# A change to a kernel

A Trainium2 kernel in raw Bass. Each change is traced through the code before it is run; then its result is given, and at the end why.

## The inputs

From the reference program:

~~~python
kernel_name = 'mk_prb_d1_jaxref_r4_515a58'
~~~

The reference program's inputs, by name, type and shape:

~~~text
L0_attn_hidden_states: float32 [1, 2048, 512]
L0_attn_w_qkv: float32 [1536, 512]
L0_attn_w_o: float32 [512, 512]
L0_ffn_gate_W_packed: int32 [4096, 256]
L0_ffn_gate_scales: float32 [4096, 16]
L0_ffn_up_W_packed: int32 [4096, 256]
L0_ffn_up_scales: float32 [4096, 16]
L0_ffn_down_W_packed: int32 [512, 2048]
L0_ffn_down_scales: float32 [512, 128]
~~~

## The kernel

This version passes the check below. Parts that the changes do not touch are left out, as marked.

~~~python
import numpy as np
import concourse.bass as bass
from concourse import mybir
from contextlib import ExitStack
F32 = mybir.dt.float32
F32R = mybir.dt.float32r
BF16 = mybir.dt.bfloat16
F16 = mybir.dt.float16
I32 = mybir.dt.int32
ALU = mybir.AluOpType
ACT = mybir.ActivationFunctionType
AX = mybir.AxisListType
P = 128
S = 2048
H = 512
NH = 16
D = H // NH
MLP = 4096
KT = H // P
TT = S // P
W = 512
TC = S // W
# ... lines 23 to 25 left out
SCALE = 1.0 / float(np.sqrt(np.float32(D)))
def mm3(nc, out, w_hi, w_lo, x_hi, x_lo, first, last):
    nc.tensor.matmul(out, w_hi, x_hi, start=first, stop=False)
    nc.tensor.matmul(out, w_hi, x_lo, start=False, stop=False)
    return nc.tensor.matmul(out, w_lo, x_hi, start=False, stop=last)
def norm_and_project(nc, x, wqkv_t, qk_scratch, v_scratch, xn_lo_scratch, xn_hi, xn_lo):
# ... lines 32 to 34 left out
    UNITS = UNITS_QK + TT
    SLOTS = 4
    with ExitStack() as ctx:
        def sb(name, shape, dt):
            return ctx.enter_context(nc.sbuf_tensor(name, shape, dt))
        def sem(name):
            return ctx.enter_context(nc.semaphore(name))
# ... lines 42 to 45 left out
        ident = sb("ident1", [P, P], F32)
# ... lines 47 to 54 left out
        pt = ctx.enter_context(nc.psum_tensor("pt", [P, 2, W], F32))
        pj = ctx.enter_context(nc.psum_tensor("pj", [P, SLOTS, W], F32))
# ... lines 57 to 74 left out
        block = ctx.enter_context(nc.Block())
        @block.sync
        def _(sp):
# ... lines 78 to 87 left out
            for u in range(UNITS):
                sp.wait_ge(hi_made, u + 1)
                if u < UNITS_QK:
                    sp.wait_ge(lo_made, u + 1)
                    ot, tc = divmod(u, TC)
                    rows = slice((ot % KT) * P, (ot % KT + 1) * P)
                    for part, tile in ((0, out_hi), (1, out_lo)):
                        sp.dma_start(qk_scratch[ot // KT, part, rows, tc * W:(tc + 1) * W],
# ... lines 96 to 107 left out
        def _(pool):
            nc.gpsimd.memset(ident[:, :], 0.0).then_inc(ident_made, 1)
            pool.wait_ge(ident_made, 1)
            nc.gpsimd.affine_select(out=ident[:, :], in_=ident[:, :], compare_op=ALU.not_equal, fill=1.0,
                                    base=0, pattern=[[-1, P]], channel_multiplier=1).then_inc(ident_made, 1)
        @block.scalar
        def _(act):
            def root(i):
                act.wait_ge(stats_made, (2 * PER + 1) * (i + 1))
                cols = slice(i * PER, (i + 1) * PER)
                nc.scalar.activation(std[:, cols], var_eps[:, cols], ACT.Sqrt).then_inc(std_made, 1)
            root(0)
            for i in range(LOADS):
                if i + 1 < LOADS:
                    root(i + 1)
                if i > 0:
                    act.wait_ge(w_loaded[i - 1], 16)
                    nc.scalar.activation(w_hi[:, :, (i - 1) * H:i * H], w_sb[:, :, (i - 1) * H:i * H],
                                         ACT.Copy).then_inc(w_hi_made, 1)
                for tt in range(i * PER, (i + 1) * PER):
                    act.wait_ge(transposed, tt + 1)
                    nc.scalar.activation(xn_hi[:, :, tt * P:(tt + 1) * P],
                                         pt[:, tt % 2, :].rearrange("p (k t) -> p k t", k=KT),
                                         ACT.Copy).then_inc(xn_hi_made, 1)
            for u in range(UNITS):
                act.wait_ge(projected, u + 1)
                if u < UNITS_QK:
                    if u >= SLOTS:
                        act.wait_ge(stored[u % SLOTS], 32 * (u // SLOTS))
                    nc.scalar.activation(out_hi[:, u % SLOTS, :], pj[:, u % SLOTS, :],
                                         ACT.Copy).then_inc(hi_made, 1)
                else:
# ... lines 140 to 142 left out
                    nc.scalar.activation(out_v[:, tt % 2, :], pj[:, u % SLOTS, :], ACT.Copy).then_inc(hi_made, 1)
        @block.vector
        def _(dve):
            def norm(i):
                n = (2 * PER + 1) * i
                cols = slice(i * PER, (i + 1) * PER)
                dve.wait_ge(x_loaded[i], 16)
                for tt in range(i * PER, (i + 1) * PER):
                    nc.vector.bn_stats(stats[:, tt, :], x_sb[:, tt, :]).then_inc(stats_made, 1)
                for k, tt in enumerate(range(i * PER, (i + 1) * PER)):
                    dve.wait_ge(stats_made, n + PER + k)
                    nc.vector.bn_aggr(mean_var[:, tt, :], stats[:, tt, :]).then_inc(stats_made, 1)
                dve.wait_ge(stats_made, n + 2 * PER)
                nc.vector.tensor_scalar(var_eps[:, cols], mean_var[:, cols, 1], EPS, None,
                                        ALU.add).then_inc(stats_made, 1)
                dve.wait_ge(std_made, i + 1)
                nc.vector.reciprocal(rstd[:, cols], std[:, cols]).then_inc(rstd_made, 1)
                dve.wait_ge(rstd_made, i + 1)
                for tt in range(i * PER, (i + 1) * PER):
                    nc.vector.tensor_scalar(x_sb[:, tt, :], x_sb[:, tt, :], mean_var[:, tt, 0:1],
                                            rstd[:, tt:tt + 1], ALU.subtract, ALU.mult).then_inc(xn_made, 1)
            norm(0)
            for i in range(LOADS):
                if i + 1 < LOADS:
                    norm(i + 1)
                if i > 0:
                    dve.wait_ge(w_hi_made, i)
                    cols = slice((i - 1) * H, i * H)
                    nc.vector.tensor_tensor(w_lo[:, :, cols], w_sb[:, :, cols], w_hi[:, :, cols].bitcast(F32),
                                            ALU.subtract).then_inc(w_lo_made, 1)
                for tt in range(i * PER, (i + 1) * PER):
                    dve.wait_ge(xn_hi_made, tt + 1)
                    cols = slice(tt * P, (tt + 1) * P)
                    nc.vector.tensor_tensor(xn_lo[:, :, cols],
                                            pt[:, tt % 2, :].rearrange("p (k t) -> p k t", k=KT),
                                            xn_hi[:, :, cols].bitcast(F32), ALU.subtract).then_inc(xn_lo_made, 1)
            for u in range(UNITS_QK):
                dve.wait_ge(hi_made, u + 1)
                nc.vector.tensor_tensor(out_lo[:, u % SLOTS, :], pj[:, u % SLOTS, :],
                                        out_hi[:, u % SLOTS, :].bitcast(F32), ALU.subtract).then_inc(lo_made, 1)
        @block.tensor
        def _(pe):
            pe.wait_ge(ident_made, 2)
            for tt in range(TT):
                pe.wait_ge(xn_made, tt + 1)
                if tt >= 2:
                    pe.wait_ge(xn_lo_made, tt - 1)
                for kt in range(KT):
                    par, half = divmod(kt, 2)
                    first = 2 * P * half + par
                    last = nc.tensor.transpose(pt[:, tt % 2, kt * P:(kt + 1) * P],
                                               x_sb[:, tt, first:first + 2 * P - 1:2], ident[:, :])
                last.then_inc(transposed, 1)
            pe.wait_ge(xn_lo_made, TT)
            for u in range(UNITS):
                if u % (KT * TC) == 0:
                    pe.wait_ge(w_lo_made, u // (KT * TC) + 1)
                if u >= SLOTS:
                    if u - SLOTS < UNITS_QK:
                        pe.wait_ge(lo_made, u - SLOTS + 1)
                    else:
                        pe.wait_ge(hi_made, u - SLOTS + 1)
                for kt in range(KT):
                    if u < UNITS_QK:
                        ot, tc = divmod(u, TC)
                        o, t = slice(ot * P, (ot + 1) * P), slice(tc * W, (tc + 1) * W)
                        last = mm3(nc, pj[:, u % SLOTS, :], w_hi[:, kt, o], w_lo[:, kt, o],
                                   xn_hi[:, kt, t], xn_lo[:, kt, t], kt == 0, kt == KT - 1)
                    else:
                        tt = u - UNITS_QK
                        o, t = slice(2 * H, 3 * H), slice(tt * P, (tt + 1) * P)
                        last = mm3(nc, pj[:, u % SLOTS, :], xn_hi[:, kt, t], xn_lo[:, kt, t],
                                   w_hi[:, kt, o], w_lo[:, kt, o], kt == 0, kt == KT - 1)
                last.then_inc(projected, 1)
def attention(nc, qk_scratch, v_scratch, sum_scratch, rsum_scratch, wo_t, wo_sb, attn_t):
    PAIRS = NH // 2
    PB = 2
# ... lines 220 to 231 stand in the diff
    UNITS = [(a, i, b, min(W, P * (i + 1) - b * W))
             for r in range(TC) for i in range(4 * r, 4 * r + 4) for b in range(r + 1) for a in range(2)]
    NU = len(UNITS)
    UNITS_TO = [sum(1 for a, i, b, w in UNITS if i < 4 * r + 4) for r in range(TC)]
# ... lines 236 to 266 stand in the diff
        def sem(name):
            return ctx.enter_context(nc.semaphore(name))
# ... lines 269 to 275 stand in the diff
        compact = sb("compact", [P, 2 * S // P], F32)
        rcompact = sb("rcompact", [P, 2 * S // P], F32)
        max_part = sb("max_part", [P, 2, TT, TC], F32)
        row_max = sb("row_max", [P, 2, TT], F32)
        rest1 = sb("rest1", [P, 2, TT], F32)
        rest2 = sb("rest2", [P, 2, TT], F32)
        max_cols = sb("max_cols", [P, 2, TT, D], BF16)
        ident = sb("ident_bf", [P, P], BF16)
# ... lines 284 to 292 stand in the diff
        qk_loaded = [[sem(f"qk_loaded{i}{a}") for a in range(2)] for i in range(PB)]
        v_loaded = [sem(f"v_loaded{i}") for i in range(PB)]
        scored = sem("scored")
        maxed = sem("maxed")
        row_maxed = sem("row_maxed")
        split_step = sem("split_step")
        max_split = sem("max_split")
        max_turned = sem("max_turned")
        max_rows = sem("max_rows")
        st_ready = sem("st_ready")
        exp_done = sem("exp_done")
        pv_done = sem("pv_done")
        o_copied = sem("o_copied")
        o_stored = [sem(f"o_stored{i}") for i in range(2)]
        sums_loaded = sem("sums_loaded")
        sums_inverted = sem("sums_inverted")
        rsums_out = sem("rsums_out")
        rows_loaded = sem("rows_loaded")
        normalised = sem("normalised")
        inverted = sem("inverted")
        divided = sem("divided")
        wo_loaded = sem("wo_loaded")
        block = ctx.enter_context(nc.Block())
        NC = 4
        NF = 2 * 2 * PB + PB
# ... lines 318 to 325 stand in the diff
                for strip, (q_part, k_part) in enumerate(((0, 0), (0, 1), (1, 0))):
                    to = slice(strip * D, (strip + 1) * D)
                    sp.dma_start(q_stack[p % PB][a][to, :].bitcast(F32),
                                 qk_scratch[0, q_part, rows, :]).then_inc(qk_loaded[p % PB][a], 16)
                    sp.dma_start(k_stack[p % PB][a][to, :].bitcast(F32),
                                 qk_scratch[1, k_part, rows, :]).then_inc(qk_loaded[p % PB][a], 16)
        def load_v(sp, p):
            for a in range(2):
                sp.dma_start(v_stack[p % PB][:, :, a, 0:D],
                             v_scratch[:, 2 * p + a, :].rearrange("(t p) d -> p t d", p=P)
                             ).then_inc(v_loaded[p % PB], 16)
        @block.sync
        def _(sp):
            load_pair(sp, 0)
            load_v(sp, 0)
            load_pair(sp, 1)
            load_v(sp, 1)
            sp.dma_start(wo_sb[:, :, :], wo_t.rearrange("(k p) o -> p k o", p=P)).then_inc(wo_loaded, 16)
            def store_chunk(p, qc):
                c = p * TC + qc
                sp.wait_ge(o_copied, c + 1)
                for a in range(2):
                    rows = 2 * a * D
                    sp.dma_start(attn_rows(p, a, qc), o_sb[rows:rows + D, c % 2, :]).then_inc(o_stored[c % 2], 16)
                    sp.dma_start(sum_scratch[2 * p + a:2 * p + a + 1, qc * W:(qc + 1) * W],
                                 o_sb[rows + D:rows + ONE, c % 2, :]).then_inc(o_stored[c % 2], 16)
            def load_sums(p):
                for stored in o_stored:
                    sp.wait_ge(stored, 64 * (p + 1) * (TC // 2))
                if p:
                    sp.wait_ge(sums_inverted, p)
                sp.dma_start(compact[:, :], sum_scratch[2 * p:2 * p + 2, :].rearrange("h (a b) -> (h a) b", b=2 * S // P)
                             ).then_inc(sums_loaded, 16)
            def load_reciprocals(p):
                sp.wait_ge(sums_inverted, p + 1)
                sp.dma_start(rsum_scratch[2 * p:2 * p + 2, :].rearrange("h (a b) -> (h a) b", b=2 * S // P),
                             rcompact[:, :]).then_inc(rsums_out, 16)
                sp.wait_ge(rsums_out, 16 * (p + 1))
                if p >= 2:
                    sp.wait_ge(normalised, TC * (p - 1))
                for a in range(2):
                    rows = (2 * (p % 2) + a) * D
                    sp.dma_start(rsum_rows[rows:rows + D, :],
# ... lines 369 to 384 stand in the diff
        def _(pool):
            nc.gpsimd.memset(ident[:, :], 0.0).then_inc(consts, 1)
            nc.gpsimd.memset(score_mask[:, :], 0.0).then_inc(consts, 1)
            nc.gpsimd.memset(mask_k[:, :], 0.0).then_inc(consts, 1)
            nc.gpsimd.memset(max_cols[:, :, :, :], 0.0).then_inc(consts, 1)
            pool.wait_ge(consts, NC)
            nc.gpsimd.affine_select(out=ident[:, :], in_=ident[:, :], compare_op=ALU.not_equal, fill=1.0,
                                    base=0, pattern=[[-1, P]], channel_multiplier=1).then_inc(consts, 1)
            nc.gpsimd.affine_select(out=score_mask[:, W - P:], in_=score_mask[:, W - P:], compare_op=ALU.is_ge,
                                    fill=MASKED, base=0, pattern=[[-1, P]], channel_multiplier=1).then_inc(consts, 1)
            nc.gpsimd.affine_select(out=mask_k[:, :], in_=mask_k[:, :], compare_op=ALU.is_ge, fill=MASKED,
                                    base=0, pattern=[[1, P]], channel_multiplier=-1).then_inc(consts, 1)
            pool.wait_ge(consts, NC + 3)
            n = 0
            for i in range(PB):
                for k in k_stack[i]:
                    nc.gpsimd.memset(k[ROWS:P, :].bitcast(F32), 0.0).then_inc(filled, 1)
                    pool.wait_ge(filled, n + 1)
                    nc.gpsimd.memset(k[ROWS:ROWS + 3, :].bitcast(F32), -1.0).then_inc(filled, 1)
                    pool.wait_ge(filled, n + 2)
                    n += 2
                nc.gpsimd.memset(v_stack[i][:, :, :, D:VW], 1.0).then_inc(filled, 1)
                n += 1
                pool.wait_ge(filled, n)
            def split(p, r, before):
                n = p * TC + r
                tiles = slice(4 * r, 4 * r + 4)
                pool.wait_ge(row_maxed, n + 1)
                if before:
                    pool.wait_ge(normalised, before)
                if p:
                    pool.wait_ge(max_turned, turn_index[p - 1, r, 1] + 1)
                nc.gpsimd.tensor_copy(max_cols[:, :, tiles, 0], row_max[:, :, tiles]).then_inc(split_step, 1)
                pool.wait_ge(split_step, 4 * n + 1)
                nc.gpsimd.tensor_tensor(rest1[:, :, tiles], row_max[:, :, tiles], max_cols[:, :, tiles, 0],
                                        ALU.subtract).then_inc(split_step, 1)
                pool.wait_ge(split_step, 4 * n + 2)
                nc.gpsimd.tensor_copy(max_cols[:, :, tiles, 1], rest1[:, :, tiles]).then_inc(split_step, 1)
                pool.wait_ge(split_step, 4 * n + 3)
                nc.gpsimd.tensor_tensor(rest2[:, :, tiles], rest1[:, :, tiles], max_cols[:, :, tiles, 1],
                                        ALU.subtract).then_inc(split_step, 1)
                pool.wait_ge(split_step, 4 * n + 4)
                nc.gpsimd.tensor_copy(max_cols[:, :, tiles, 2], rest2[:, :, tiles]).then_inc(max_split, 1)
            def normalise(p, qc, before):
                rows = slice(2 * (p % 2) * D, (2 * (p % 2) + 2) * D)
                here = attn_t[rows, (p // 2) * S + qc * W:(p // 2) * S + (qc + 1) * W]
                pool.wait_ge(rows_loaded, 32 * (p + 1))
                pool.wait_ge(max_split, before)
                if p * TC + qc:
                    pool.wait_ge(normalised, p * TC + qc)
# ... lines 435 to 485 stand in the diff
                part = max_part[:, a, i, b:b + 1]
                dve.wait_ge(scored, n + 1)
                if b == i // 4:
# ... lines 489 to 499 stand in the diff
                if p:
                    dve.wait_ge(max_split, (p - 1) * TC + r + 1)
                nc.vector.reduce_max(row_max[:, :, tiles], max_part[:, :, tiles, 0:r + 1], AX.X).then_inc(row_maxed, 1)
            def invert_sums(p):
                dve.wait_ge(sums_loaded, 16 * (p + 1))
                if p:
# ... lines 506 to 621 stand in the diff
    CHUNKS = MLP // CN
    PAIR = 2
    ROUND = PAIR * TC
    NB = 8
    REP = P // NB
    GELU_A = 0.044715
    GELU_B = 0.7978845608028654
    CODE_SCALE = float(2 ** 14)
    with ExitStack() as ctx:
        acc = acc[:, :].rearrange("p (k t) -> p k t", k=KT)
        def sb(name, shape, dt):
            return ctx.enter_context(nc.sbuf_tensor(name, shape, dt))
        def sem(name):
            return ctx.enter_context(nc.semaphore(name))
        packed = [sb("packed", [P, 3, W], I32)[:, :, :], wo_sb[:, 0:3, :].bitcast(I32)]
        scales = [sb(f"scales{i}", [P, 2, W], F32) for i in range(2)]
        down_scales = [sb("down_scales", [P, W], F32)[:, :], wo_sb[:, 3, :]]
        high = sb("high", [P, W], I32)
        pair = sb("pair", [P, W], I32)
        magnitude = sb("magnitude", [P, W], I32)
        weight = sb("weight", [P, 2, W], F32)
        w_hi = [sb(f"w_hi{i}", [P, 3, 2, W], F32R) for i in range(2)]
        w_lo = [sb(f"w_lo{i}", [P, 3, 2, W], F32R) for i in range(2)]
        gate = sb("gate", [P, 2, W], F32)
        poly = sb("poly", [P, 2, W], F32)
        inter = sb("inter", [P, 2, W], F32)
        i_hi = sb("i_hi", [P, 2, 2, W], F32R)
        i_lo = sb("i_lo", [P, 2, 2, W], F32R)
        p_gate = ctx.enter_context(nc.psum_tensor("p_gate", [P, 2, W], F32))
        p_up = ctx.enter_context(nc.psum_tensor("p_up", [P, 2, W], F32))
        p_out = ctx.enter_context(nc.psum_tensor("p_out", [P, KT, W], F32))
        xt_slots = [gate, poly, inter, scales[1]]
        def xt_slot(tc, half):
            return xt_slots[2 * (tc % 2) + half][:, :, :]
        def wo_banks(tc, half):
            return p_out[:, 2 * half:2 * half + 2, :] if tc % 2 else (p_gate, p_up)[half][:, :, :]
        xt_loaded = [sem(f"xt_loaded{tc}") for tc in range(TC)]
        xn_lo_loaded = sem("xn_lo_loaded")
        wo_projected = sem("wo_projected")
        wo_added = sem("wo_added")
        loaded = [sem(f"ffn_loaded{i}") for i in range(2)]
        unpacked = sem("unpacked")
        weight_hi = sem("weight_hi")
        weight_lo = sem("weight_lo")
        gate_done = sem("gate_done")
        up_done = sem("up_done")
        down_done = sem("down_done")
        gate_out = sem("gate_out")
        poly_done = sem("poly_done")
        pool_turns = sem("pool_turns")
        tanh_done = sem("tanh_done")
        gelu_done = sem("gelu_done")
        inter_done = sem("inter_done")
        i_hi_done = sem("i_hi_done")
        i_lo_done = sem("i_lo_done")
        added = sem("added")
        out_stored = sem("out_stored")
        block = ctx.enter_context(nc.Block())
        def load_chunk(sp, c, par):
            cols = bass.ds(c * CN, CN)
            for m, pk in enumerate((gate_p, up_p)):
                sp.dma_start(packed[par][:, m, :].rearrange("p (k n) -> p k n", k=2),
                             pk[:, cols].rearrange("(k p) n -> p k n", p=P)).then_inc(loaded[par], 16)
            sp.dma_start(packed[par][:, 2, :], down_p[bass.ds(c * P, P), :]).then_inc(loaded[par], 16)
            for b in range(NB):
                rows = slice(b * REP, (b + 1) * REP)
                sp.dma_start(scales[par][rows, :, :].rearrange("p m (k n) -> p m k n", k=2),
                             gate_up_s[:, :, b, cols].partition_broadcast(REP)).then_inc(loaded[par], 16)
                sp.dma_start(down_scales[par][rows, :], down_s[bass.ds(c * NB + b, 1), :].rearrange("a h -> (a h)")
                             .partition_broadcast(REP)).then_inc(loaded[par], 16)
        LOADED = 16 * (3 + 2 * NB)
        @block.sync
        def _(sp):
            load_chunk(sp, 0, 0)
            for tc in range(TC):
                for half in range(2):
                    if tc >= 2:
                        sp.wait_ge(wo_added, 2 * (tc - 2) + half + 1)
                    rows = slice(half * 2 * P, (half + 1) * 2 * P)
                    sp.dma_start(xt_slot(tc, half), x_t[rows, tc * W:(tc + 1) * W]
# ... lines 702 to 707 left out
            def round_(i, last):
                for half in range(PAIR):
                    c = PAIR * i + half
                    if not last:
# ... lines 712 to 729 left out
        def _(act):
            def hi_weights(c, par, m, first=False):
                act.wait_ge(unpacked, 7 * (3 * c + m + 1))
                if not first:
                    act.wait_ge(*((up_done, (c - 1) * TC + 1) if m < 2 else (down_done, (c - 1) * TC + 2)))
                nc.scalar.activation(w_hi[par][:, m, :, :], weight[:, :, :], ACT.Copy,
                                     scale=CODE_SCALE).then_inc(weight_hi, 1)
            def elementwise(n, buf):
                act.wait_ge(gate_done, n + 1)
                act.wait_ge(gelu_done, n + 1)
                nc.scalar.activation(gate[:, :, :], p_gate[:, :, :], ACT.Copy).then_inc(gate_out, 1)
# ... lines 741 to 746 left out
                nc.scalar.activation(i_hi[:, buf, :, :], inter[:, :, :], ACT.Copy).then_inc(i_hi_done, 1)
# ... lines 748 to 754 left out
            for m in range(3):
                hi_weights(0, 0, m, first=True)
# ... lines 757 to 760 left out
        def _(pool):
            def elementwise(n):
                pool.wait_ge(gate_out, 2 * n + 4)
                pool.sem_inc(pool_turns, 1)
                nc.gpsimd.tensor_scalar(poly[:, :, :], poly[:, :, :], GELU_A, 1.0, ALU.mult,
                                        ALU.add).then_inc(poly_done, 1)
                pool.wait_ge(poly_done, 2 * n + 1)
                nc.gpsimd.tensor_tensor(poly[:, :, :], poly[:, :, :], gate[:, :, :], ALU.mult).then_inc(poly_done, 1)
# ... lines 769 to 774 left out
        def _(dve):
            def unpack(c, par, m, loads, first=False):
# ... lines 777 to 781 left out
                if not (first and m == 0):
# ... lines 783 to 800 left out
                nc.vector.tensor_tensor(weight[:, :, :], codes, sc, ALU.mult).then_inc(unpacked, 1)
            def lo_weights(c, par, m):
                dve.wait_ge(weight_hi, 3 * c + m + 1)
                nc.vector.scalar_tensor_tensor(w_lo[par][:, m, :, :], weight[:, :, :], CODE_SCALE,
                                               w_hi[par][:, m, :, :].bitcast(F32), ALU.mult,
                                               ALU.subtract).then_inc(weight_lo, 1)
            def elementwise(n, buf):
                dve.wait_ge(tanh_done, n + 1)
                nc.vector.scalar_tensor_tensor(inter[:, :, :], inter[:, :, :], 1.0, gate[:, :, :],
                                               ALU.add, ALU.mult).then_inc(gelu_done, 1)
                dve.wait_ge(gelu_done, n + 2)
                dve.wait_ge(up_done, n + 2)
                nc.vector.scalar_tensor_tensor(inter[:, :, :], inter[:, :, :], 0.5, p_up[:, :, :],
                                               ALU.mult, ALU.mult).then_inc(inter_done, 1)
# ... lines 815 to 832 left out
            for tc in range(TC):
                if tc < 3:
                    unpack(0, 0, tc, 1, first=True)
# ... lines 836 to 844 left out
        def _(pe):
            def gate_and_up(i, j, n):
                par = j // TC % 2
                tokens = slice((j % TC) * W, (j % TC + 1) * W)
                for m, bank, free, done in ((0, p_gate, gate_out, gate_done), (1, p_up, inter_done, up_done)):
# ... lines 850 to 852 left out
                    for nt in range(2):
                        for kt in range(KT):
                            rows = slice((kt % 2) * CN + nt * P, (kt % 2) * CN + (nt + 1) * P)
                            last = mm3(nc, bank[:, nt, :], w_hi[par][:, m, kt // 2, rows],
                                       w_lo[par][:, m, kt // 2, rows], xn_hi[:, kt, tokens], xn_lo[:, kt, tokens],
                                       kt == 0, kt == KT - 1)
                    last.then_inc(done, 1)
            def down(i, j, n):
# ... lines 861 to 865 left out
                for ot in range(KT):
                    for nt in range(2):
                        last = mm3(nc, p_out[:, ot, :], w_hi[par][:, 2, nt, ot * P:(ot + 1) * P],
                                   w_lo[par][:, 2, nt, ot * P:(ot + 1) * P], i_hi[:, j % 2, nt, :],
                                   i_lo[:, j % 2, nt, :], nt == 0, nt == 1)
                last.then_inc(down_done, 1)
# ... lines 872 to 879 left out
            for tc in range(TC):
                for half in range(2):
                    if tc >= 2:
                        pe.wait_ge(wo_added, 2 * (tc - 2) + half + 1)
                    for i in range(2):
                        ot = 2 * half + i
                        for g in range(KT):
                            last = nc.tensor.matmul(wo_banks(tc, half)[:, i, :], wo_sb[:, g, ot * P:(ot + 1) * P],
                                                    acc[:, g, tc * W:(tc + 1) * W], start=g == 0, stop=g == KT - 1)
                last.then_inc(wo_projected, 1)
# ... lines 890 to 894 left out
def layer(nc, x, x_t, wqkv_t, wo_t, gate_p, up_p, gate_up_s, down_p, down_s, out_t):
    qk_scratch = nc.dram_tensor("qk_scratch", (2, 2, H, S), F32).ap()
    v_scratch = nc.dram_tensor("v_scratch", (S, NH, D), F32).ap()
# ... lines 898 to 900 left out
    with nc.sbuf_tensor("xn_hi", [P, KT, S], F32R) as xn_hi:
        with nc.sbuf_tensor("xn_lo_made", [P, KT, S], F32R) as xn_lo:
            norm_and_project(nc, x, wqkv_t, qk_scratch, v_scratch, xn_lo_scratch, xn_hi, xn_lo)
        with (nc.sbuf_tensor("acc", [P, KT * S], F32) as acc,
              nc.sbuf_tensor("wo_sb", [P, KT, H], F32) as wo_sb):
            attention(nc, qk_scratch, v_scratch, sum_scratch, rsum_scratch, wo_t, wo_sb, acc)
            with nc.sbuf_tensor("xn_lo", [P, KT, S], F32R) as xn_lo:
                project_and_feed_forward(nc, x_t, xn_lo_scratch, gate_p, up_p, gate_up_s, down_p, down_s,
                                         xn_hi, xn_lo, wo_sb, acc, out_t)
def kernel(**inputs):
# ... lines 911 to 914 left out
    a = {k[3:]: _np.asarray(v) for k, v in inputs.items()}
# ... lines 916 to 932 left out
    for name, v in laid.items():
        v = _np.ascontiguousarray(v)
        arrays[f"in_{name}"] = v
        args.append(nc.dram_tensor(f"in_{name}", v.shape, _mybir.dt.from_np(v.dtype), kind="ExternalInput").ap())
    args.append(nc.dram_tensor("out_t", (H, S), _mybir.dt.float32, kind="ExternalOutput").ap())
# ... lines 938 to 940 left out
~~~

## The check

Each version is built for the chip and then run in the instruction-level simulator with its race detector on. The run must end, and the outputs must be finite and agree with the reference within bounds. A version can fail by a data race, a semaphore race, a deadlock, NaN or inf, wrong values, a read of memory that it has not written, or a refusal by the build. The simulator fills memory that was never written with NaN and refuses most reads of bytes that still belong to an earlier tile.

## Change 1, to the kernel above

~~~diff
--- before.py
+++ after.py
@@ -220,12 +220,21 @@
     ROWS = 3 * D
     VW = 2 * D
     ONE = D + 1
-    E_BUFS = 4
-    LEAD = 2
+    GS = 4
+    LEAD = 4
+    PH = 1
+    ST_BUFS = 3
+    E_BUFS = 16
+    S_BUFS = 4
+    UNITS_GROUP = 8
+    UNITS_FIRST = 12
+    UNITS_AHEAD = 56
+    TURN_LEAD = 1
     STEPS = [(qc, kt, max(0, kt * P - qc * W)) for qc in range(TC) for kt in range(4 * qc + 4)]
     NS = len(STEPS)
     NSTEP = PAIRS * NS
-    ND = NSTEP // 2
+    NG = NSTEP // GS
+    PIECES = 2 // PH
     CHUNK_END = {s: STEPS[s][0] for s in range(NS) if s + 1 == NS or STEPS[s + 1][0] != STEPS[s][0]}
     CHUNK_START = [next(s for s in range(NS) if STEPS[s][0] == qc) for qc in range(TC)]
     DIAG = [kt >= 4 * qc for qc, kt, _ in STEPS]
@@ -236,31 +245,31 @@
     NUNIT = PAIRS * NU
     MASKED_UNITS = [n for n in range(NUNIT) if UNITS[n % NU][2] == UNITS[n % NU][1] // 4]
     FIRST = UNITS_TO[1]
-    DOUBLES_AHEAD = 12
     unit_end, done = [], FIRST
-    for d in range(ND):
-        done = min(NUNIT, max(done + 4, min(done + 6, 4 * (d + 1) + 4 * DOUBLES_AHEAD)))
+    for k in range(NG):
+        done = min(NUNIT, max(done + UNITS_GROUP, min(done + UNITS_FIRST, UNITS_GROUP * (k + 1) + UNITS_AHEAD)))
         unit_end.append(done)
-    def units_of(d):
-        return list(range(unit_end[d - 1] if d else FIRST, unit_end[d]))
-    def doubles_with_batch(p, r):
-        last = p * NU + UNITS_TO[r]
-        return -1 if last <= FIRST else next(d for d in range(ND) if unit_end[d] >= last)
-    BATCHES = {d: [] for d in range(-1, ND)}
-    TURNS = {d: [] for d in range(-1, ND)}
+    def units_of(k):
+        return list(range(unit_end[k - 1] if k else FIRST, unit_end[k]))
+    BATCHES = {k: [] for k in range(-1, NG)}
+    TURNS = {k: [] for k in range(-1, NG)}
     for p in range(PAIRS):
         for r in range(TC):
-            BATCHES[doubles_with_batch(p, r)].append((p, r))
+            last = p * NU + UNITS_TO[r]
+            BATCHES[-1 if last <= FIRST else next(k for k in range(NG) if unit_end[k] >= last)].append((p, r))
+            wanted = (p * NS + CHUNK_START[r] - LEAD) // GS
             for a in range(2):
-                first = p * NS + CHUNK_START[r] - LEAD
-                due = first // 2 - 1
-                if r < 2:
-                    due = p * NS // 2 - 4 + r
-                TURNS[max(-1, due)].append((p, r, a))
+                TURNS[max(-1, -1 if p == 0 and r < 2 else wanted if p == 0 else wanted - TURN_LEAD)].append((p, r, a))
     turn_index = {}
-    for d in range(-1, ND):
-        for t in TURNS[d]:
+    for k in range(-1, NG):
+        for t in TURNS[k]:
             turn_index[t] = len(turn_index)
+    ring = list(range(FIRST)) + TURNS[-1]
+    for k in range(NG):
+        ring += TURNS[k] + units_of(k)
+    slot = {what: n for n, what in enumerate(ring)}
+    def piece(x):
+        return x // PIECES, range(2) if PH == 2 else (x % 2,)
     with ExitStack() as ctx:
         def sb(name, shape, dt):
             return ctx.enter_context(nc.sbuf_tensor(name, shape, dt))
@@ -269,7 +278,7 @@
         q_stack = [[sb(f"q_stack{i}{a}", [P, S], F32R) for a in range(2)] for i in range(PB)]
         k_stack = [[sb(f"k_stack{i}{a}", [P, S], F32R) for a in range(2)] for i in range(PB)]
         v_stack = [sb(f"v_stack{i}", [P, TT, 2, VW], F32) for i in range(PB)]
-        e_sb = sb("e_sb", [P, E_BUFS, 2, W], F32)
+        e_sb = sb("e_sb", [P, E_BUFS, PH, W], F32)
         o_sb = sb("o_sb", [P, 2, W], F32)
         recip = sb("recip", [P, W], F32)
         rsum_rows = sb("rsum_rows", [P, S], F32)
@@ -284,9 +293,9 @@
         mask_k = sb("mask_k", [P, P], BF16)
         score_mask = sb("score_mask", [P, W], F32)
         masked_scores = sb("masked_scores", [P, 2, W], F32)
-        p_st = ctx.enter_context(nc.psum_tensor("p_st", [P, 2, 2, W], F32))
-        p_s = ctx.enter_context(nc.psum_tensor("p_s", [P, 2, W], F32))
-        p_o = ctx.enter_context(nc.psum_tensor("p_o", [P, 2, W], F32))
+        p_st = ctx.enter_context(nc.psum_tensor("p_st", [P, ST_BUFS, PH, W], F32))
+        p_s = ctx.enter_context(nc.psum_tensor("p_s", [P, S_BUFS, W], F32))
+        p_o = ctx.enter_context(nc.psum_tensor("p_o", [P, W], F32))
         consts = sem("consts")
         filled = sem("filled")
         o_cleared = sem("o_cleared")
@@ -318,8 +327,6 @@
         def attn_rows(p, a, qc):
             cols = slice((p // 2) * S + qc * W, (p // 2) * S + (qc + 1) * W)
             return attn_t[(2 * (p % 2) + a) * D:(2 * (p % 2) + a + 1) * D, cols]
-        def turn_bank(r):
-            return 1 if r == 3 else 0
         def load_pair(sp, p):
             for a in range(2):
                 rows = slice((2 * p + a) * D, (2 * p + a + 1) * D)
@@ -369,16 +376,19 @@
                                  rsum_scratch[2 * p + a, :].partition_broadcast(D)).then_inc(rows_loaded, 16)
             for p in range(PAIRS):
                 if 0 < p < PAIRS - 1:
-                    sp.wait_ge(st_ready, p * NS)
+                    sp.wait_ge(st_ready, p * NS * PIECES)
                     load_pair(sp, p + 1)
                     sp.wait_ge(pv_done, p * NS)
                     load_v(sp, p + 1)
                 if p > 0:
                     store_chunk(p - 1, TC - 1)
                     load_sums(p - 1)
+                if p < PAIRS - 1:
+                    store_chunk(p, 0)
+                if p > 0:
                     load_reciprocals(p - 1)
                 if p < PAIRS - 1:
-                    for qc in range(TC - 1):
+                    for qc in range(1, TC - 1):
                         store_chunk(p, qc)
             sp.wait_ge(wo_loaded, 16)
         @block.gpsimd
@@ -435,51 +445,59 @@
                 nc.gpsimd.tensor_tensor(here, here, rsum_rows[rows, qc * W:(qc + 1) * W],
                                         ALU.mult).then_inc(normalised, 1)
             splits = products = 0
-            for d in range(-1, ND):
-                for p, r in BATCHES[d]:
+            for k in range(-1, NG):
+                for p, r in BATCHES[k]:
                     split(p, r, products)
                     splits += 1
-                p, s = divmod(2 * d, NS)
-                if p > 0 and s in (14, 16, 26, 28):
+                p, s = divmod(GS * k, NS)
+                if p > 0 and s in (24, 28, 32, 36):
                     normalise(p - 1, products % TC, splits)
                     products += 1
         @block.scalar
         def _(act):
             def max_row(p, r, a):
                 act.wait_ge(max_turned, turn_index[p, r, a] + 1)
-                nc.scalar.activation(q_stack[p % PB][a][ROWS:P, r * W:(r + 1) * W], p_o[ROWS:P, turn_bank(r), :],
-                                     ACT.Copy).then_inc(max_rows, 1)
-            def exps(g):
+                nc.scalar.activation(q_stack[p % PB][a][ROWS:P, r * W:(r + 1) * W],
+                                     p_s[ROWS:P, slot[p, r, a] % S_BUFS, :], ACT.Copy).then_inc(max_rows, 1)
+            def exps(x):
+                g, heads = piece(x)
+                if g >= NSTEP:
+                    return
                 w = W - STEPS[g % NS][2]
-                act.wait_ge(st_ready, g + 1)
-                if g >= E_BUFS:
-                    act.wait_ge(pv_done, g - E_BUFS + 1)
-                nc.scalar.activation(e_sb[:, g % E_BUFS, :, 0:w], p_st[:, g % 2, :, 0:w], ACT.Exp,
+                act.wait_ge(st_ready, x + 1)
+                if x >= E_BUFS:
+                    act.wait_ge(pv_done, piece(x - E_BUFS)[0] + 1)
+                nc.scalar.activation(e_sb[:, x % E_BUFS, :, 0:w], p_st[:, x % ST_BUFS, :, 0:w], ACT.Exp,
                                      scale=SCALE).then_inc(exp_done, 1)
             def copy_out(p, qc):
                 c = p * TC + qc
+                rows = slice(0, VW + ONE if p < PAIRS - 1 else P)
                 act.wait_ge(pv_done, p * NS + CHUNK_START[qc] + 4 * (qc + 1))
-                if c >= 2:
+                if p == PAIRS - 1 and qc == 2:
+                    act.wait_ge(divided, 2)
+                elif c >= 2:
                     act.wait_ge(o_stored[c % 2], 64 * (c // 2))
-                nc.scalar.activation(o_sb[0:VW + ONE, c % 2, :], p_o[0:VW + ONE, qc % 2, :],
-                                     ACT.Copy).then_inc(o_copied, 1)
+                nc.scalar.activation(o_sb[rows, c % 2, :], p_o[rows, :], ACT.Copy).then_inc(o_copied, 1)
+            def copy_out_before(k):
+                p, s = divmod(GS * k - 1, NS)
+                if k > 0 and s in CHUNK_END:
+                    copy_out(p, CHUNK_END[s])
             for t in TURNS[-1]:
                 max_row(*t)
-            for g in range(LEAD):
-                exps(g)
-            for d in range(ND):
-                p, s = divmod(2 * d - 1, NS)
-                if d and s in CHUNK_END:
-                    if p < PAIRS - 1:
-                        copy_out(p, CHUNK_END[s])
-                for g in (2 * d + LEAD, 2 * d + LEAD + 1):
-                    if g < NSTEP:
-                        exps(g)
-                for t in TURNS[d]:
+            for x in range(LEAD * PIECES):
+                exps(x)
+            for k in range(NG):
+                x = (GS * k + LEAD) * PIECES
+                for n in range(3):
+                    exps(x + n)
+                for t in TURNS[k]:
                     max_row(*t)
+                copy_out_before(k)
+                for n in range(3, GS * PIECES):
+                    exps(x + n)
         @block.vector
         def _(dve):
-            nc.vector.memset(p_o[:, :, :], 0.0).then_inc(o_cleared, 1)
+            nc.vector.memset(p_o[:, :], 0.0).then_inc(o_cleared, 1)
             dve.wait_ge(consts, NC + 3)
             def unit_max(n):
                 a, i, b, w = UNITS[n % NU]
@@ -489,11 +507,11 @@
                     m = MASKED_UNITS.index(n)
                     if m >= 2:
                         dve.wait_ge(maxed, MASKED_UNITS[m - 2] + 1)
-                    nc.vector.tensor_tensor_reduce(out=masked_scores[:, m % 2, 0:w], in0=p_s[:, n % 2, 0:w],
+                    nc.vector.tensor_tensor_reduce(out=masked_scores[:, m % 2, 0:w], in0=p_s[:, slot[n] % S_BUFS, 0:w],
                                                    in1=score_mask[:, W - w:], scale=1.0, scalar=NO_MAX, op0=ALU.add,
                                                    op1=ALU.max, accum_out=part).then_inc(maxed, 1)
                 else:
-                    nc.vector.reduce_max(part, p_s[:, n % 2, 0:w], AX.X).then_inc(maxed, 1)
+                    nc.vector.reduce_max(part, p_s[:, slot[n] % S_BUFS, 0:w], AX.X).then_inc(maxed, 1)
             def join_parts(p, r):
                 tiles = slice(4 * r, 4 * r + 4)
                 dve.wait_ge(maxed, p * NU + UNITS_TO[r])
@@ -506,116 +524,138 @@
                     dve.wait_ge(rsums_out, 16 * p)
                 nc.vector.reciprocal(rcompact[:, :], compact[:, :]).then_inc(sums_inverted, 1)
             def divide(qc):
-                p = PAIRS - 1
-                dve.wait_ge(pv_done, p * NS + CHUNK_START[qc] + 4 * (qc + 1))
-                if qc:
-                    dve.wait_ge(divided, 2 * qc)
-                nc.vector.reciprocal(recip[:, :], p_o[:, qc % 2, :]).then_inc(inverted, 1)
-                dve.wait_ge(inverted, qc + 1)
+                p, c = PAIRS - 1, (PAIRS - 1) * TC + qc
+                dve.wait_ge(o_copied, c + 1)
+                for a in range(2):
+                    rows, sums = slice(2 * a * D, 2 * a * D + D), slice(2 * a * D + D, 2 * a * D + VW)
+                    if qc:
+                        dve.wait_ge(divided, 2 * qc)
+                    nc.vector.reciprocal(recip[rows, :], o_sb[sums, c % 2, :]).then_inc(inverted, 1)
+                for a in range(2):
+                    rows = slice(2 * a * D, 2 * a * D + D)
+                    dve.wait_ge(inverted, 2 * qc + a + 1)
+                    nc.vector.tensor_tensor(attn_rows(p, a, qc), o_sb[rows, c % 2, :], recip[rows, :],
+                                            ALU.mult).then_inc(divided, 1)
+            def divide_last():
+                p, qc = PAIRS - 1, TC - 1
+                dve.wait_ge(pv_done, NSTEP)
+                dve.wait_ge(divided, 2 * qc)
+                nc.vector.reciprocal(recip[:, :], p_o[:, :]).then_inc(inverted, 1)
+                dve.wait_ge(inverted, 2 * qc + 1)
                 for a in range(2):
                     rows = 2 * a * D
-                    nc.vector.tensor_tensor(attn_rows(p, a, qc), p_o[rows:rows + D, qc % 2, :],
+                    nc.vector.tensor_tensor(attn_rows(p, a, qc), p_o[rows:rows + D, :],
                                             recip[rows + D:rows + VW, :], ALU.mult).then_inc(divided, 1)
             for n in range(FIRST):
                 unit_max(n)
                 for p, r in BATCHES[-1]:
                     if n + 1 == UNITS_TO[r]:
                         join_parts(p, r)
-            for d in range(ND):
-                p, s = divmod(2 * d - 1, NS)
-                if p == PAIRS - 1 and s in CHUNK_END:
-                    divide(CHUNK_END[s])
-                if p and s == 7:
+            for k in range(NG):
+                p, s = divmod(GS * k, NS)
+                if p and s == 16:
                     invert_sums(p - 1)
-                for n in units_of(d):
+                for n in units_of(k):
                     unit_max(n)
-                for p, r in BATCHES[d]:
-                    join_parts(p, r)
-            divide(TC - 1)
+                for p_, r in BATCHES[k]:
+                    join_parts(p_, r)
+                if p == PAIRS - 1 and s in (20, 24, 28):
+                    divide({20: 0, 24: 1, 28: 2}[s])
+            divide_last()
         @block.tensor
         def _(pe):
+            def bank_free(n):
+                before = ring[n - S_BUFS] if n >= S_BUFS else None
+                if before in turn_index:
+                    pe.wait_ge(max_rows, turn_index[before] + 1)
+                elif before is not None:
+                    pe.wait_ge(maxed, before + 1)
             def scores(n):
                 p, u = divmod(n, NU)
                 a, i, b, w = UNITS[u]
                 if u < 2:
                     pe.wait_ge(qk_loaded[p % PB][a], 96 * (p // PB + 1))
-                if n >= 2:
-                    pe.wait_ge(maxed, n - 1)
-                nc.tensor.matmul(p_s[:, n % 2, 0:w], q_stack[p % PB][a][0:ROWS, i * P:(i + 1) * P],
+                bank_free(slot[n])
+                nc.tensor.matmul(p_s[:, slot[n] % S_BUFS, 0:w], q_stack[p % PB][a][0:ROWS, i * P:(i + 1) * P],
                                  k_stack[p % PB][a][0:ROWS, b * W:b * W + w], start=True, stop=True
                                  ).then_inc(scored, 1)
             def turn_max(p, r, a):
+                n = slot[p, r, a]
                 pe.wait_ge(max_split, p * TC + r + 1)
-                if r < 2:
-                    if p:
-                        pe.wait_ge(o_copied, (p - 1) * TC + 3)
-                elif p < PAIRS - 1:
-                    pe.wait_ge(o_copied, p * TC + r - 1)
-                else:
-                    pe.wait_ge(divided, 2 * (r - 1))
-                if turn_index[p, r, a]:
-                    pe.wait_ge(max_rows, turn_index[p, r, a])
+                bank_free(n)
                 for t in range(W // P):
-                    last = nc.tensor.matmul(p_o[ROWS:P, turn_bank(r), t * P:(t + 1) * P],
+                    last = nc.tensor.matmul(p_s[ROWS:P, n % S_BUFS, t * P:(t + 1) * P],
                                             max_cols[:, a, 4 * r + t, :], ident[:, :], start=True, stop=True)
                 last.then_inc(max_turned, 1)
-            def scores_t(g):
+            def scores_t(x):
+                g, heads = piece(x)
+                if g >= NSTEP:
+                    return
                 p, s = divmod(g, NS)
                 qc, kt, q0 = STEPS[s]
                 if kt == 0:
-                    pe.wait_ge(max_rows, turn_index[p, qc, 1] + 1)
-                if g >= 2:
-                    pe.wait_ge(exp_done, g - 1)
-                for a in range(2):
-                    last = nc.tensor.matmul(p_st[:, g % 2, a, 0:W - q0], k_stack[p % PB][a][:, kt * P:(kt + 1) * P],
+                    pe.wait_ge(max_rows, turn_index[p, qc, heads[-1]] + 1)
+                if x >= ST_BUFS:
+                    pe.wait_ge(exp_done, x - ST_BUFS + 1)
+                for n, a in enumerate(heads):
+                    last = nc.tensor.matmul(p_st[:, x % ST_BUFS, n, 0:W - q0],
+                                            k_stack[p % PB][a][:, kt * P:(kt + 1) * P],
                                             q_stack[p % PB][a][:, qc * W + q0:(qc + 1) * W], start=True,
-                                        stop=not DIAG[s])
+                                            stop=not DIAG[s])
                 if DIAG[s]:
-                    for a in range(2):
-                        last = nc.tensor.matmul(p_st[:, g % 2, a, 0:P], ident[:, :], mask_k[:, :], start=False,
+                    for n, a in enumerate(heads):
+                        last = nc.tensor.matmul(p_st[:, x % ST_BUFS, n, 0:P], ident[:, :], mask_k[:, :], start=False,
                                                 stop=True)
                 last.then_inc(st_ready, 1)
             def product_v(g):
                 p, s = divmod(g, NS)
                 qc, kt, q0 = STEPS[s]
-                c = p * TC + qc
                 if s == 0:
                     pe.wait_ge(v_loaded[p % PB], 32 * (p // PB + 1))
-                if kt == 0:
-                    pe.wait_ge(max_rows, max(i for t, i in turn_index.items() if t[0] == p and t[1] <= max(1, qc)) + 1)
-                    if c >= 2:
-                        if p < PAIRS - 1 or qc < 2:
-                            pe.wait_ge(o_copied, c - 1)
-                        else:
-                            pe.wait_ge(divided, 2 * (qc - 1))
-                pe.wait_ge(exp_done, g + 1)
+                if kt == 0 and p * TC + qc:
+                    pe.wait_ge(o_copied, p * TC + qc)
+                pe.wait_ge(exp_done, (g + 1) * PIECES)
                 width = ONE if p < PAIRS - 1 else VW
                 for a in range(2):
-                    last = nc.tensor.matmul(p_o[a * VW:a * VW + width, qc % 2, q0:], v_stack[p % PB][:, kt, a, 0:width],
-                                            e_sb[:, g % E_BUFS, a, 0:W - q0], start=kt == 0, stop=s in CHUNK_END)
+                    x = g * PIECES + (a if PH == 1 else 0)
+                    last = nc.tensor.matmul(p_o[a * VW:a * VW + width, q0:], v_stack[p % PB][:, kt, a, 0:width],
+                                            e_sb[:, x % E_BUFS, a if PH == 2 else 0, 0:W - q0], start=kt == 0,
+                                            stop=s in CHUNK_END)
                 last.then_inc(pv_done, 1)
             pe.wait_ge(consts, NC + 3)
             for n in range(FIRST):
                 scores(n)
-            pe.wait_ge(o_cleared, 1)
             for t in TURNS[-1]:
                 turn_max(*t)
             pe.wait_ge(filled, NF)
-            for g in range(LEAD):
-                scores_t(g)
-            for d in range(ND):
-                units = units_of(d)
-                spread = [units[i * len(units) // 4:(i + 1) * len(units) // 4] for i in range(4)]
-                for i in range(2):
-                    for n in spread[2 * i]:
+            for x in range(LEAD * PIECES):
+                scores_t(x)
+            pe.wait_ge(o_cleared, 1)
+            for k in range(NG):
+                x = (GS * k + LEAD) * PIECES
+                units = units_of(k)
+                def some_units(part, parts):
+                    for n in units[part * len(units) // parts:(part + 1) * len(units) // parts]:
                         scores(n)
-                    if 2 * d + LEAD + i < NSTEP:
-                        scores_t(2 * d + LEAD + i)
-                    for n in spread[2 * i + 1]:
-                        scores(n)
-                    for t in TURNS[d][i::2]:
-                        turn_max(*t)
-                    product_v(2 * d + i)
+                for t in TURNS[k]:
+                    turn_max(*t)
+                for n in range(3):
+                    scores_t(x + n)
+                some_units(0, 8)
+                some_units(1, 8)
+                scores_t(x + 3)
+                some_units(2, 8)
+                scores_t(x + 4)
+                some_units(3, 8)
+                scores_t(x + 5)
+                some_units(4, 8)
+                some_units(5, 8)
+                scores_t(x + 6)
+                some_units(6, 8)
+                scores_t(x + 7)
+                for g in range(GS * k, GS * k + GS):
+                    product_v(g)
+                some_units(7, 8)
 def project_and_feed_forward(nc, x_t, xn_lo_scratch, gate_p, up_p, gate_up_s, down_p, down_s, xn_hi, xn_lo, wo_sb,
                              acc, out_t):
     CN = 2 * P
~~~

### Trace

1. Diff hunks in order.
 - Constants: GS=4, LEAD=4, PH=1, ST_BUFS=3, E_BUFS=16, S_BUFS=4. Loops go over groups k, and pieces replace steps in `p_st` and `e_sb`.
 - Schedule tables: `unit_end`, `BATCHES`, `TURNS`, `turn_index`, `ring`, `slot`, `piece`.
 - `e_sb` becomes [P,16,1,W]; `p_st` has 3 banks, `p_s` 4, `p_o` 1.
 - SP: `st_ready` threshold times PIECES; `store_chunk(p, 0)` moves before `load_reciprocals(p - 1)`.
 - Pool: `normalise` at s 24, 28, 32, 36.
 - ACT: `max_row` reads `p_s`; `exps` works per piece; `copy_out` also covers the last pair; the block order is new.
 - DVE: `slot` indexing, `divide` from `o_sb`, and `divide_last`.
 - PE: `bank_free`, turns into `p_s`, per-piece `scores_t`, a single `p_o`, and a new interleave.

2. PSUM: 3 + 4 + 1 = 8 banks of 2 KiB, which is exactly the 8 banks per partition.

3. SBUF in bytes per partition during attention.
 - `xn_hi` 32768, `acc` 32768, `wo_sb` 8192.
 - q stacks 32768, k stacks 32768, v stacks 16384, `e_sb` 32768.
 - `o_sb` 4096, `recip` 2048, `rsum_rows` 8192; these and the above sum to 202752.
 - `compact` and `rcompact` 256, `max_part` 512, `row_max` and the rests 384, `max_cols` 2048, `ident` and `mask_k` 512, `score_mask` 2048, `masked_scores` 4096; together 9856.
 - Total 212608. The Trainium skill's page on SBUF gives about 208 KiB usable, 212992 bytes. It fits by a few hundred bytes at most, a thin margin.

4. Tables.
 - Steps per chunk are 4, 8, 12, 16, so NS=40, CHUNK_START=[0,4,12,24], NSTEP=320, NG=80, PIECES=2.
 - UNITS_TO=[8,24,48,80], FIRST=24. `unit_end` starts 36, 48, 60, 72, 84 and is 8k+64 from k=7 to k=72.
 - Batches: (0,0) and (0,1) at -1, (0,2) at k=1, (0,3) at k=4. For p of 2 or more: 10p-7, 10p-5, 10p-2, 10p+2.
 - Turns for p=0: r=0,1 at -1; r=2 wanted (12-4)//4=2, so k=2; r=3 wanted (24-4)//4=5, so k=5. For p>0, TURN_LEAD subtracts one: 10p-2, 10p-1, 10p+1, 10p+4.
 - Every turn comes after its batch, so `max_split` is reachable.

5. Does the `p_s` ring order its four banks? PE issues FIRST units, TURNS[-1], then TURNS[k] and units_of(k), the order of `ring`. `bank_free` waits for the consumer of `ring[n - 4]`: `maxed` at before+1 for a unit, `max_rows` at turn_index+1 for a turn. Slot 24, turn (0,0,0), waits for maxed 21, unit 20. Each bank's DVE or ACT read therefore precedes its next PE write.

6. Are the E buffers safe? `exps(x)` with x>=16 waits for `pv_done` at piece(x-16)[0]+1. For x=24 that is piece 8, g=4, pv_done 5, reached in PE block 1. Piece x in `p_st` waits for `exp_done` at x-2, which covers x-3, the former user of the bank.

7. Can the new ACT order be satisfied together with PE's order? ACT block k runs `for n in range(3): exps(x + n)`, and only then `for t in TURNS[k]: max_row(*t)`. PE block k runs `turn_max(*t)` and then `scores_t(x + n)`.
 - Startup: TURNS[-1] holds (0,0,0), (0,0,1), (0,1,0), (0,1,1), indices 0 to 3. ACT runs their `max_row` before any exps, so `max_rows` reaches 4. Pieces 0 to 7 run.
 - k=0: x=8, step 4, chunk 1, kt=0. PE needs max_rows 3 for a=0 and 4 for a=1. Both are met.
 - k=1: x=16, steps 8 to 11, no kt=0, no turns. `copy_out(0, 0)` needs pv_done 4, from block 0. This passes.
 - k=2: x=(8+4)*2=24. `piece(24)` gives g=12, heads (0,), and STEPS[12] is chunk 2, kt=0.

8. Block k=2 in detail. TURNS[2] is (0,2,0), (0,2,1), indices 4 and 5.
 - PE issues both `turn_max` calls. The second's bank_free looks four ring entries back, to a unit, so DVE frees it. PE then reaches `scores_t(24)`, where `pe.wait_ge(max_rows, turn_index[p, qc, heads[-1]] + 1)` asks for 5.
 - ACT has posted 4. Its next instructions are `exps(24)`, which begins with `act.wait_ge(st_ready, x + 1)`, that is 25.
 - The 25th `st_ready` increment is the one at the end of `scores_t(24)`. The 5th `max_rows` increment comes from `max_row(0,2,0)`, placed after `exps(24)`, `exps(25)` and `exps(26)` in ACT's stream.
 - So ACT waits for PE's piece 24, while PE waits for an ACT instruction behind that same wait.

9. Could another increment meet either wait? `max_rows` is incremented only in `max_row`, `st_ready` only in `scores_t`. The conditional parses as -1 for p=0 with r<2, `wanted` for p=0 otherwise, and `wanted - TURN_LEAD` for p>0, so the p=0 turns for r=2 get no lead. No early return applies, since g=12 is under 320. The cycle is closed on every schedule. k=5 has the same shape (x=48, g=24, chunk 3), but is never reached.

10. Remaining places.
 - For p>0 the turn precedes its use by a block, so this cycle is absent.
 - SP stores (p,0) before awaiting `sums_inverted`, letting the c=4p+2 copy proceed.
 - Last-pair `divide`: `inverted` counts 2, 4, 6, then 7 in `divide_last`. `divided` 2 guards the reuse of `o_sb` slot 0. The multiply's two SBUF inputs start in the same quadrant.
 - `p_o` is one bank. The two heads fill quadrants 0-1 and 2-3, so their start flags do not clear each other, by the zero region the Trainium skill's PSUM page describes. For pairs before the last, rows 33 to 63 come from the memset, behind `o_cleared`.

11. Weighing: the SBUF margin is small but positive, and no race appears before block 2. The certain fault is the ACT/PE cycle at k=2, with max_rows at 4 against 5 and st_ready at 24 against 25. The run should stop there before any output is formed.

Verdict before the run: it deadlocks (chance of passing: 3 in 100).

### Result

The version deadlocked.

~~~text
DeadlockException: Deadlock detected!
simulate(): machine quiescent with 16 timeline(s) still parked — deadlock:
  core 0 I-1388: parked on SemWait { wait: SyncWait { sync_type: semaphore, id: 146, ant_name: Some("o_copied"), wait_mode: sem_ge_imm, wait_value: Some(2), wait_reg: None }, receive_overhead_ns: 0 }
  core 0 I-1754: parked on SemWait { wait: SyncWait { sync_type: semaphore, id: 138, ant_name: Some("row_maxed"), wait_mode: sem_ge_imm, wait_value: Some(4), wait_reg: None }, receive_overhead_ns: 35 }
  core 0 I-2273: parked on SemWait { wait: SyncWait { sync_type: semaphore, id: 143, ant_name: Some("st_ready"), wait_mode: sem_ge_imm, wait_value: Some(25), wait_reg: None }, receive_overhead_ns: 4 }
  core 0 I-4458: parked on SemWait { wait: SyncWait { sync_type: semaphore, id: 136, ant_name: Some("scored"), wait_mode: sem_ge_imm, wait_value: Some(49), wait_reg: None }, receive_overhead_ns: 7 }
[cut]
~~~

## Trying a fix

Steps 7 and 8 of the trace found this fault. In the cut message, I-2273 parks on `st_ready` 25, the wait of `exps(24)`; I-1388 on `o_copied` 2, I-1754 on `row_maxed` 4 and I-4458 on `scored` 49 wait downstream of the stopped PE. `max_row` must precede the block's first `exps`.

~~~diff
--- before.py
+++ after.py
@@ -489,8 +489,8 @@
             for k in range(NG):
                 x = (GS * k + LEAD) * PIECES
+                for t in TURNS[k]:
+                    max_row(*t)
                 for n in range(3):
                     exps(x + n)
-                for t in TURNS[k]:
-                    max_row(*t)
                 copy_out_before(k)
                 for n in range(3, GS * PIECES):
~~~

ACT now takes turns before exponentials, as PE issues them, so `max_rows` reaches 6 before `scores_t(24)`; block 5 is mended too. Each `max_row` depends only on PE work preceding its block's scores. Giving turns of pair 0 a lead instead would put `turn_max(0,2,0)` before the block 1 units its split needs. Counts and space stay unchanged. The main risk is a fault in later blocks that the deadlock hid, such as in the final divisions. Chance of passing: 86 in 100.

The patched version passed the check.

The run confirms that ACT's order closed the cycle, and no second fault showed; the patched version was not run on a chip. The patch cures the fault. For pairs after 0, whose turn already comes a group before its use, it was not needed, but it puts no new wait on PE before the `exps`: PE issues the block's `turn_max` calls before `scores_t(x)`, so `max_turned` has already been raised when `exps(x)` can pass its wait on `st_ready`. "`max_rows` reaches 6 before `scores_t(24)`" is too strong: that call waits for 5, and `scores_t(25)` is the first that waits for 6.

## Why change 1 failed

A wait must not stand ahead of the increment that the engine meant to satisfy it is itself waiting for. The turns of pair 0 for chunks 2 and 3 get `wanted` without a lead, so turn and use share a group. Before the change ACT also ran `exps` before `max_row`, but `due = first // 2 - 1` put the chunk 2 turn at double 4 and its use at double 5.

A chip would hang too (not run): the cycle is in the code's semaphores, and the Trainium skill's page on debugging hangs names unsatisfiable waits as a cause.

The trace in hindsight. Steps 7 and 8 decided it, and both hold. The tables, the 8 PSUM banks and the 212608 bytes agree with the code when recounted. Step 10's claim that later pairs are free of the cycle rests on the code: their turns come a group before their use. The patched version moves `max_row` ahead for those pairs too, so its run does not test that claim. The pass does support the thin space margin and the last pair's division path, which the patch leaves alone. None of these points rested on left-out lines.

To carry over. When a change sets how many groups ahead a handoff is scheduled, take each case with zero lead and compare the two engines' order inside that group. The producer's increment must not stand behind a wait that the consumer satisfies only after receiving it.
